# State-space long convolution with top-8 router scaling and expert bias

A Trainium2 kernel in raw Bass, and a series of changes to it. Each change is traced through the code, then its result is given.

The kernel handles 64 channels as 32 groups of two; `run` unrolls the first four groups, loops `Fori` over the next 24 and unrolls the rest with two trailing groups that empty the pipeline. GpSimd, vector and scalar engines build sine and exponential tables, the tensor engine turns them into filters in `filter_p`, and the sync queue writes these to DRAM and reads them back as Toeplitz tiles. Tiles and inputs are split into F32R high and low parts, and `convolve` sums three products per block into the two `y` tensors, which the vector engine masks into four `zs` slots. The router then makes logits in `logit_p`, folds and transposes them into `token_p`, takes a softmax with the top eight kept, and scales `zs` by `wsum_p` and adds `bias_p` before the residual and the store. All ordering between engines is by semaphores, most of whose thresholds follow the group number; `token_p`, `wsum_p` and `filter_p` share one PSUM bank, `bank_s`, while `logit_p` and `weight_p` share `bank_t`.

## The inputs

The reference program's inputs, by name, type and shape:

~~~text
x: float32 [128, 64, 1024]
itok_B_78_3631: int32 [128]
L0_cond_log_dt: float32 [64]
L0_cond_C: float32 [64, 64, 2]
L0_cond_log_A_real: float32 [64, 64]
L0_cond_A_imag: float32 [64, 64]
L0_cond_D: float32 [64]
L0_ffn_router_weight: float32 [64, 1024]
L0_ffn_router_bias: float32 [64]
L0_ffn_expert_bias: float32 [64, 1024]
~~~

## The kernel

This version passes the check below.

~~~python
from contextlib import ExitStack
import numpy as np
import concourse.bass as bass
from concourse import mybir
F32 = mybir.dt.float32
F32R = mybir.dt.float32r
I32 = mybir.dt.int32
ALU = mybir.AluOpType
ACT = mybir.ActivationFunctionType
P = 128
B, H, L = 128, 64, 1024
N, E, TOP = 64, 64, 8
NC = L // P
HALF = NC // 2
G = H // 2
UNROLL = 4
HB = 2 * UNROLL
NI, NA = 64, L // 64
NJ = NI + 2 * NA
ROW = P + L
ROUND = 1.5 * 2.0 ** 23
ROUND18 = 1.5 * 2.0 ** 5
TWO_PI = 6.283184
LOWEST = -3.4028235e38
LN2_HI, LN2_LO = 0.693359375, -2.12194440e-4
LOG2_E = 1.4426950408889634
def inverse_two_pi_parts():
    x = 1.0 / (2.0 * np.pi)
    c1 = np.round(x * 2 ** 14) / 2 ** 14
    c2 = np.round((x - c1) * 2 ** 26) / 2 ** 26
    return float(c1), float(c2), float(x - c1 - c2)
def build(nc, x, x_rev, lens, modes, d_skip, router, router_bias, expert_bias, steps, offsets, l_index,
          identity, fold, halves, out):
    ctx = ExitStack()
    with ctx:
        def sb(name, shape, dt=F32):
            return ctx.enter_context(nc.sbuf_tensor(name, shape, dt))
        def ps(name, shape):
            return ctx.enter_context(nc.psum_tensor(name, shape, F32))
        def sem(name):
            return ctx.enter_context(nc.semaphore(name))
        filters = nc.dram_tensor("filters", [H, ROW], F32, kind="Internal").ap()
        toeplitz = bass.AP(filters.tensor, filters.offset + 1, [[ROW, H], [1, P], [1, L]])
        xs = [sb(f"xs{i}", [P, NC, 2, B]) for i in range(2)]
        us = [sb(f"us{i}", [P, NC, 2, B]) for i in range(2)]
        u_hi = [sb(f"u_hi{i}", [P, NC, 2, B], F32R) for i in range(2)]
        u_lo = [sb(f"u_lo{i}", [P, NC, 2, B], F32R) for i in range(2)]
        toe = [sb(f"toe{i}", [P, L]) for i in range(4)]
        toe_hi = [sb(f"toe_hi{i}", [P, L], F32R) for i in range(2)]
        toe_lo = [sb(f"toe_lo{i}", [P, L], F32R) for i in range(2)]
        zs = [sb(f"zs{i}", [P, NC, 2, B]) for i in range(4)]
        mask = sb("mask", [P, NC, B])
        len_i = sb("len_i", [P, B], I32)
        len_f = sb("len_f", [P, B])
        l_idx = sb("l_idx", [P, NC])
        rwt = sb("rwt", [P, NC, E])
        rbias = sb("rbias", [P, 1])
        ebt = sb("ebt", [P, NC // 2, P])
        ident = sb("ident", [P, P])
        fold_sb = sb("fold_sb", [P, E])
        half_sb = sb("half_sb", [P, P])
        logit_t = sb("logit_t", [P, 2 * B])
        token = sb("token", [P, 2, E])
        top8 = sb("top8", [P, 2, TOP])
        neg_max = sb("neg_max", [P, 2])
        escore = sb("escore", [P, 2, E])
        esum = sb("esum", [P, 2])
        rsum = sb("rsum", [P, 2])
        dropped = sb("dropped", [P, 2, E])
        kept = sb("kept", [P, 2, E])
        weight2 = sb("weight2", [P, 2, 2, E])
        weight_t = sb("weight_t", [P, 2 * B])
        md = sb("md", [P, 5, H])
        dsk = sb("dsk", [1, H])
        st = sb("st", [P, NJ])
        off = sb("off", [P, NJ])
        cx = sb("cx", [P, 26, H])
        cb_hi = sb("cb_hi", [P, H], F32R)
        ci = sb("ci", [P, 2, H], I32)
        turn_hi = sb("turn_hi", [P, H])
        turn_lo = sb("turn_lo", [P, H])
        decay = sb("decay", [P, H])
        coef_own = sb("coef_own", [P, H])
        coef_oth = sb("coef_oth", [P, H])
        ph = sb("ph", [P, HB, NJ])
        ph_int = sb("ph_int", [P, HB, NJ])
        ph_lo = sb("ph_lo", [P, HB, NJ])
        dec = sb("dec", [P, HB, NI + NA])
        sn = sb("sn", [P, HB, NJ])
        ex = sb("ex", [P, HB, NI + NA])
        w_own = sb("w_own", [P, HB, NA])
        w_oth = sb("w_oth", [P, HB, NA])
        tab_v = sb("tab_v", [P, HB, NI])
        tab_w = sb("tab_w", [P, HB, NA])
        k_sb = sb("k_sb", [NA, 2, NI])
        zeros = sb("zeros", [H, P])
        y = [ps(f"y{i}", [P, NC, B]) for i in range(2)]
        bank_t = ps("bank_t", [P, 512])
        bank_s = ps("bank_s", [P, 512])
        bias_p = ps("bias_p", [P, 2, 2, 2 * B])
        logit_p = bank_t[:, 0:256]
        weight_p = bank_t[:, 256:512]
        token_p = bank_s[:, 0:128]
        wsum_p = bank_s[:, 128:384]
        filter_p = bank_s[0:NA, 384:512]
        x_loaded = [sem(f"x_loaded{i}") for i in range(2)]
        u_loaded = [sem(f"u_loaded{i}") for i in range(2)]
        toe_loaded = [sem(f"toe_loaded{i}") for i in range(4)]
        out_stored = [sem(f"out_stored{i}") for i in range(4)]
        modes_loaded = sem("modes_loaded")
        consts_loaded = sem("consts_loaded")
        zeros_made = sem("zeros_made")
        pad_written = sem("pad_written")
        filter_written = sem("filter_written")
        const_step = sem("const_step")
        const_hi = sem("const_hi")
        mask_ready = sem("mask_ready")
        tab_pool = sem("tab_pool")
        tab_dve = sem("tab_dve")
        tab_act = sem("tab_act")
        filter_mm = sem("filter_mm")
        k_copied = sem("k_copied")
        k_full = sem("k_full")
        toe_hi_ready = sem("toe_hi_ready")
        toe_lo_ready = sem("toe_lo_ready")
        u_hi_ready = sem("u_hi_ready")
        u_lo_ready = sem("u_lo_ready")
        conv_half = sem("conv_half")
        z_half = sem("z_half")
        logits_mm = sem("logits_mm")
        logit_t_ready = sem("logit_t_ready")
        token_mm = sem("token_mm")
        token_ready = sem("token_ready")
        max_step = sem("max_step")
        exp_done = sem("exp_done")
        drop_done = sem("drop_done")
        kept_step = sem("kept_step")
        weights_ready = sem("weights_ready")
        weight_mm = sem("weight_mm")
        weight_t_ready = sem("weight_t_ready")
        wsum_mm = sem("wsum_mm")
        bias_mm = sem("bias_mm")
        scaled = sem("scaled")
        mixed = sem("mixed")
        final = sem("final")
        block = ctx.enter_context(nc.Block())
        def run(eng, group, last):
            for g in range(UNROLL):
                group(g, 0, g)
            with eng.Fori(1, G // UNROLL - 1, 1) as it:
                for k in range(UNROLL):
                    group(it * UNROLL + k, it, k)
            for g in range(G - UNROLL, last):
                group(g, g // UNROLL, g % UNROLL)
        def there(g):
            return 0 <= g < G if isinstance(g, int) else True
        @block.sync
        def _(sp):
            sp.dma_start(md[:, :, :], modes).then_inc(modes_loaded, 16)
            sp.dma_start(st[:, :], steps).then_inc(modes_loaded, 16)
            sp.dma_start(off[:, :], offsets).then_inc(modes_loaded, 16)
            sp.dma_start(dsk[:, :], d_skip).then_inc(modes_loaded, 16)
            sp.dma_start(us[0][:, :, :, :], x_rev[0]).then_inc(u_loaded[0], 16)
            sp.dma_start(len_i[:, :], lens).then_inc(consts_loaded, 16)
            sp.dma_start(l_idx[:, :], l_index).then_inc(consts_loaded, 16)
            sp.dma_start(rwt[:, :, :], router).then_inc(consts_loaded, 16)
            sp.dma_start(rbias[:, :], router_bias).then_inc(consts_loaded, 16)
            sp.dma_start(ebt[:, :, :], expert_bias).then_inc(consts_loaded, 16)
            sp.dma_start(ident[:, :], identity).then_inc(consts_loaded, 16)
            sp.dma_start(fold_sb[:, :], fold).then_inc(consts_loaded, 16)
            sp.dma_start(half_sb[:, :], halves).then_inc(consts_loaded, 16)
            sp.dma_start(us[1][:, :, :, :], x_rev[1]).then_inc(u_loaded[1], 16)
            sp.wait_ge(zeros_made, 1)
            sp.dma_start(filters[:, 0:P], zeros[:, :]).then_inc(pad_written, 16)
            def write_filter(g):
                sp.wait_ge(k_full, g + 1)
                sp.dma_start(filters[bass.ts(g, 2), P:ROW].rearrange("s (a i) -> a s i", a=NA), k_sb[:, :, :])\
                  .then_inc(filter_written, 16)
            def load_toeplitz(g, k):
                for j in range(2):
                    slot = (2 * k + j) % 4
                    if not (isinstance(g, int) and g < 2):
                        sp.wait_ge(toe_lo_ready, 2 * g + j - 3)
                    if j == 0:
                        sp.wait_ge(filter_written, 16 * g + 16)
                    sp.dma_start(toe[slot][:, :], toeplitz[2 * g + j]).then_inc(toe_loaded[slot], 16)
            sp.wait_ge(pad_written, 16)
            write_filter(0)
            load_toeplitz(0, 0)
            write_filter(1)
            def group(g, it, k):
                if there(g + 1):
                    load_toeplitz(g + 1, k + 1)
                if there(g - 2):
                    for half in range(2):
                        sp.wait_ge(final, 2 * g - 3 + half)
                        cs = slice(half * HALF, (half + 1) * HALF)
                        sp.dma_start(out[g - 2].rearrange("p (c n) -> p c n", c=NC)[:, cs, :],
                                     zs[(k - 2) % 4][:, cs, :, :].rearrange("p c j b -> p c (j b)"))\
                          .then_inc(out_stored[(k - 2) % 4], 16)
                if there(g):
                    sp.dma_start(xs[k % 2][:, :, :, :], x[g]).then_inc(x_loaded[k % 2], 16)
                if there(g + 2):
                    sp.wait_ge(u_lo_ready, g + 1)
                    sp.dma_start(us[k % 2][:, :, :, :], x_rev[g + 2]).then_inc(u_loaded[k % 2], 16)
                    write_filter(g + 2)
            run(sp, group, G + 2)
            for i in range(4):
                sp.wait_ge(out_stored[i], 32 * (G // 4))
        @block.gpsimd
        def _(pool):
            nc.gpsimd.memset(zeros[:, :], 0.0).then_inc(zeros_made, 1)
            def tables(nb):
                hs = bass.ts(nb, HB)
                stb = st[:, :].unsqueeze(1).broadcast_to([P, HB, NJ])
                offb = off[:, :].unsqueeze(1).broadcast_to([P, HB, NJ])
                if not (isinstance(nb, int) and nb == 0):
                    pool.wait_ge(tab_dve, 10 * nb)
                pool.wait_ge(modes_loaded, 64)
                nc.gpsimd.tensor_tensor(ph[:, :, :], turn_hi[:, hs].unsqueeze(2).broadcast_to([P, HB, NJ]), stb,
                                        ALU.mult).then_inc(tab_pool, 1)
                pool.wait_ge(tab_pool, 4 * nb + 1)
                nc.gpsimd.tensor_tensor(ph[:, :, :], ph[:, :, :], offb, ALU.add).then_inc(tab_pool, 1)
                nc.gpsimd.tensor_tensor(ph_lo[:, :, :], turn_lo[:, hs].unsqueeze(2).broadcast_to([P, HB, NJ]), stb,
                                        ALU.mult).then_inc(tab_pool, 1)
                nc.gpsimd.tensor_tensor(dec[:, :, :],
                                        decay[:, hs].unsqueeze(2).broadcast_to([P, HB, NI + NA]),
                                        st[:, 0:NI + NA].unsqueeze(1).broadcast_to([P, HB, NI + NA]),
                                        ALU.mult).then_inc(tab_pool, 1)
            def residual(g, it, k, half):
                cs = slice(half * HALF, (half + 1) * HALF)
                pool.wait_ge(x_loaded[k % 2], 32 * it + 16 * (k // 2) + 16)
                pool.wait_ge(mixed, 2 * g + half + 1)
                nc.gpsimd.tensor_tensor(zs[k % 4][:, cs, :, :], zs[k % 4][:, cs, :, :], xs[k % 2][:, cs, :, :],
                                        ALU.add).then_inc(final, 1)
            def split_toeplitz(g, k, j):
                pool.wait_ge(toe_hi_ready, 2 * g + j + 1)
                nc.gpsimd.tensor_tensor(toe_lo[j][:, :], toe[(2 * k + j) % 4][:, :], toe_hi[j][:, :].bitcast(F32),
                                        ALU.subtract).then_inc(toe_lo_ready, 1)
            pool.wait_ge(const_step, 1000)
            tables(0)
            split_toeplitz(0, 0, 0)
            def group(g, it, k):
                if there(g):
                    split_toeplitz(g, k, 1)
                if there(g - 2):
                    residual(g - 2, it, k - 2, 0)
                if there(g + 1):
                    split_toeplitz(g + 1, k + 1, 0)
                if there(g - 2):
                    residual(g - 2, it, k - 2, 1)
                if k == 0 and there(g + UNROLL):
                    tables(it + 1)
            run(pool, group, G + 2)
        @block.scalar
        def _(act):
            def split(g, it, k):
                act.wait_ge(u_loaded[k % 2], 32 * it + 16 * (k // 2) + 16)
                if not (isinstance(g, int) and g < 2):
                    act.wait_ge(conv_half, 4 * g - 4)
                nc.scalar.activation(u_hi[k % 2][:, :, :, :], us[k % 2][:, :, :, :], ACT.Copy)\
                  .then_inc(u_hi_ready, 1)
            def tables(nb):
                act.wait_ge(tab_dve, 10 * nb + 5)
                nc.scalar.activation(sn[:, :, :], ph[:, :, :], ACT.Sin, scale=TWO_PI).then_inc(tab_act, 1)
                act.wait_ge(tab_pool, 4 * nb + 4)
                nc.scalar.activation(ex[:, :, :], dec[:, :, :], ACT.Exp).then_inc(tab_act, 1)
            def take_filter(g):
                if not (isinstance(g, int) and g == 0):
                    act.wait_ge(filter_written, 16 * g)
                act.wait_ge(filter_mm, g + 1)
                nc.scalar.activation(k_sb[:, :, :].rearrange("a j i -> a (j i)"), filter_p, ACT.Copy)\
                  .then_inc(k_copied, 1)
            def split_toeplitz(g, it, k, j):
                slot = (2 * k + j) % 4
                act.wait_ge(toe_loaded[slot], 32 * it + 16 * ((2 * k + j) // 4) + 16)
                if not (isinstance(g, int) and g == 0):
                    act.wait_ge(conv_half, 4 * g + 2 * j - 2)
                nc.scalar.activation(toe_hi[j][:, :], toe[slot][:, :], ACT.Copy).then_inc(toe_hi_ready, 1)
            act.wait_ge(const_hi, 1)
            nc.scalar.activation(cb_hi[:, :], cx[:, 0, :], ACT.Copy).then_inc(const_hi, 1)
            act.wait_ge(const_hi, 3)
            nc.scalar.activation(cx[:, 10, :], cx[:, 9, :], ACT.Sin, scale=TWO_PI).then_inc(const_hi, 1)
            nc.scalar.activation(cx[:, 11, :], cx[:, 9, :], ACT.Sin, scale=TWO_PI / 2).then_inc(const_hi, 1)
            split(0, 0, 0)
            tables(0)
            take_filter(0)
            take_filter(1)
            split_toeplitz(0, 0, 0, 0)
            act.wait_ge(consts_loaded, 128)
            def group(g, it, k):
                if there(g - 2):
                    act.wait_ge(weight_mm, g - 1)
                    if not (isinstance(g, int) and g == 2):
                        act.wait_ge(bias_mm, 2 * (g - 2))
                    nc.scalar.activation(weight_t[:, :], weight_p, ACT.Copy).then_inc(weight_t_ready, 1)
                if there(g):
                    split_toeplitz(g, it, k, 1)
                if there(g + 1):
                    split(g + 1, it, k + 1)
                if k == 1 and there(g + UNROLL - 1):
                    tables(it + 1)
                if there(g - 1):
                    act.wait_ge(logits_mm, g)
                    nc.scalar.activation(logit_t[:, :], logit_p, ACT.Identity, bias=rbias[:, 0:1])\
                      .then_inc(logit_t_ready, 1)
                if there(g - 1):
                    act.wait_ge(token_mm, g)
                    if not (isinstance(g, int) and g == 1):
                        act.wait_ge(weights_ready, g - 1)
                    nc.scalar.activation(token[:, :, :].rearrange("p j e -> p (j e)"), token_p, ACT.Copy)\
                      .then_inc(token_ready, 1)
                if there(g + 2):
                    take_filter(g + 2)
                if there(g + 1):
                    split_toeplitz(g + 1, it, k + 1, 0)
                if there(g - 1):
                    act.wait_ge(max_step, 3 * g)
                    for j in range(2):
                        ins = nc.scalar.activation(escore[:, j, :], token[:, j, :], ACT.Exp,
                                                   bias=neg_max[:, j:j + 1], accum_out=esum[:, j:j + 1])
                    ins.then_inc(exp_done, 1)
            run(act, group, G + 2)
        @block.vector
        def _(dve):
            steps_done = [0]
            def link(ins):
                steps_done[0] += 1
                ins.then_inc(const_step, 1)
                dve.wait_ge(const_step, steps_done[0])
            def tt(o, a, b, op):
                link(nc.vector.tensor_tensor(o, a, b, op))
            def ts(o, a, s1, s2, op0, op1):
                link(nc.vector.tensor_scalar(o, a, s1, s2, op0, op1))
            def stt(o, a, s, b, op0, op1):
                link(nc.vector.scalar_tensor_tensor(o, a, s, b, op0, op1))
            def exp_parts(xin, k, r, q, scale_int):
                ts(k, xin, LOG2_E, ROUND, ALU.mult, ALU.add)
                ts(k, k, ROUND, None, ALU.subtract, ALU.bypass)
                ts(k, k, -126.0, 127.0, ALU.max, ALU.min)
                stt(r, k, -LN2_HI, xin, ALU.mult, ALU.add)
                stt(r, k, -LN2_LO, r, ALU.mult, ALU.add)
                ts(scale_int, k, 127.0, 2.0 ** 23, ALU.add, ALU.mult)
                ts(q, r, 1.0 / 5040, None, ALU.mult, ALU.bypass)
                for c in (1.0 / 720, 1.0 / 120, 1.0 / 24, 1.0 / 6, 0.5, 1.0):
                    stt(q, q, c, r, ALU.add, ALU.mult)
            c = [cx[:, i, :] for i in range(26)]
            dve.wait_ge(modes_loaded, 64)
            pair = cx[:, 12:14, :]
            exp_parts(md[:, 0:2, :], cx[:, 14:16, :], cx[:, 16:18, :], cx[:, 18:20, :], ci[:, :, :])
            stt(pair, cx[:, 18:20, :], 1.0, ci[:, :, :].bitcast(F32), ALU.add, ALU.mult)
            dt, are, aim = cx[:, 12, :], cx[:, 13, :], md[:, 2, :]
            tt(c[0], aim, dt, ALU.mult)
            stt(decay[:, :], are, -1.0, dt, ALU.mult, ALU.mult)
            dve.sem_inc(const_hi, 1)
            c1, c2, c3 = inverse_two_pi_parts()
            dve.wait_ge(const_hi, 2)
            bh = cb_hi[:, :].bitcast(F32)
            tt(c[1], c[0], bh, ALU.subtract)
            ts(c[2], bh, c1, None, ALU.mult, ALU.bypass)
            ts(c[3], c[2], ROUND, ROUND, ALU.add, ALU.subtract)
            tt(c[2], c[2], c[3], ALU.subtract)
            ts(c[4], c[1], c1, None, ALU.mult, ALU.bypass)
            ts(c[5], bh, c2, None, ALU.mult, ALU.bypass)
            tt(c[3], c[2], c[4], ALU.add)
            tt(c[3], c[3], c[5], ALU.add)
            ts(turn_hi[:, :], c[3], ROUND18, ROUND18, ALU.add, ALU.subtract)
            tt(c[2], c[2], turn_hi[:, :], ALU.subtract)
            tt(c[2], c[2], c[4], ALU.add)
            tt(c[2], c[2], c[5], ALU.add)
            stt(c[2], bh, c3, c[2], ALU.mult, ALU.add)
            stt(turn_lo[:, :], c[1], c2, c[2], ALU.mult, ALU.add)
            tt(c[8], turn_hi[:, :], turn_lo[:, :], ALU.add)
            ts(c[7], c[8], ROUND, ROUND, ALU.add, ALU.subtract)
            tt(c[9], c[8], c[7], ALU.subtract)
            dve.sem_inc(const_hi, 1)
            exp_parts(decay[:, :], c[14], c[15], c[16], ci[:, 0, :])
            two_k = ci[:, 0, :].bitcast(F32)
            stt(c[17], c[16], 1.0, two_k, ALU.add, ALU.mult)
            tt(c[18], c[16], two_k, ALU.mult)
            stt(c[18], two_k, -1.0, c[18], ALU.add, ALU.add)
            dve.wait_ge(const_hi, 5)
            stt(c[19], c[11], -2.0, c[11], ALU.mult, ALU.mult)
            tt(c[20], c[19], c[17], ALU.mult)
            tt(c[20], c[20], c[18], ALU.add)
            tt(c[21], c[17], c[10], ALU.mult)
            tt(c[1], md[:, 3, :], c[20], ALU.mult)
            tt(c[2], md[:, 4, :], c[21], ALU.mult)
            tt(c[1], c[1], c[2], ALU.subtract)
            tt(c[2], md[:, 3, :], c[21], ALU.mult)
            tt(c[3], md[:, 4, :], c[20], ALU.mult)
            tt(c[2], c[2], c[3], ALU.add)
            tt(c[4], are, are, ALU.mult)
            tt(c[5], aim, aim, ALU.mult)
            tt(c[4], c[4], c[5], ALU.add)
            link(nc.vector.reciprocal(c[4], c[4]))
            tt(c[5], c[2], aim, ALU.mult)
            tt(c[6], c[1], are, ALU.mult)
            tt(c[5], c[5], c[6], ALU.subtract)
            tt(c[22], c[5], c[4], ALU.mult)
            tt(c[5], c[2], are, ALU.mult)
            tt(c[6], c[1], aim, ALU.mult)
            tt(c[5], c[5], c[6], ALU.add)
            tt(c[23], c[5], c[4], ALU.mult)
            ts(coef_own[0:N, :], cx[0:N, 22, :], 2.0, None, ALU.mult, ALU.bypass)
            ts(coef_own[N:P, :], cx[N:P, 22, :], -2.0, None, ALU.mult, ALU.bypass)
            ts(coef_oth[:, :], c[23], 2.0, None, ALU.mult, ALU.bypass)
            dve.sem_inc(const_step, 1000 - steps_done[0])
            def tables(nb, part):
                hs = bass.ts(nb, HB)
                def done(n):
                    dve.wait_ge(tab_dve, 10 * nb + n)
                if part == 0:
                    dve.wait_ge(tab_pool, 4 * nb + 3)
                    nc.vector.tensor_scalar(ph_int[:, :, :], ph[:, :, :], ROUND, ROUND, ALU.add, ALU.subtract)\
                      .then_inc(tab_dve, 1)
                    done(1)
                    nc.vector.tensor_tensor(ph[:, :, :], ph[:, :, :], ph_int[:, :, :], ALU.subtract)\
                      .then_inc(tab_dve, 1)
                    done(2)
                    nc.vector.tensor_tensor(ph[:, :, :], ph[:, :, :], ph_lo[:, :, :], ALU.add)\
                      .then_inc(tab_dve, 1)
                    done(3)
                    nc.vector.tensor_scalar(ph_int[:, :, :], ph[:, :, :], ROUND, ROUND, ALU.add, ALU.subtract)\
                      .then_inc(tab_dve, 1)
                    done(4)
                    nc.vector.tensor_tensor(ph[:, :, :], ph[:, :, :], ph_int[:, :, :], ALU.subtract)\
                      .then_inc(tab_dve, 1)
                else:
                    dve.wait_ge(tab_act, 2 * nb + 2)
                    if not (isinstance(nb, int) and nb == 0):
                        dve.wait_ge(filter_mm, UNROLL * nb)
                    nc.vector.tensor_tensor(tab_v[:, :, :], sn[:, :, 0:NI], ex[:, :, 0:NI], ALU.mult)\
                      .then_inc(tab_dve, 1)
                    nc.vector.tensor_tensor(w_own[:, :, :], sn[:, :, NI:NI + NA],
                                            coef_own[:, hs].unsqueeze(2).broadcast_to([P, HB, NA]), ALU.mult)\
                      .then_inc(tab_dve, 1)
                    nc.vector.tensor_tensor(w_oth[:, :, :], sn[:, :, NI + NA:NJ],
                                            coef_oth[:, hs].unsqueeze(2).broadcast_to([P, HB, NA]), ALU.mult)\
                      .then_inc(tab_dve, 1)
                    done(8)
                    nc.vector.tensor_tensor(w_own[:, :, :], w_own[:, :, :], w_oth[:, :, :], ALU.add)\
                      .then_inc(tab_dve, 1)
                    done(9)
                    nc.vector.tensor_tensor(tab_w[:, :, :], w_own[:, :, :], ex[:, :, NI:NI + NA], ALU.mult)\
                      .then_inc(tab_dve, 1)
            def add_skip(g):
                dve.wait_ge(k_copied, g + 1)
                nc.vector.tensor_tensor(k_sb[0:1, :, 0], k_sb[0:1, :, 0], dsk[0:1, bass.ts(g, 2)], ALU.add)\
                  .then_inc(k_full, 1)
            def split(g, k):
                dve.wait_ge(u_hi_ready, g + 1)
                nc.vector.tensor_tensor(u_lo[k % 2][:, :, :, :], us[k % 2][:, :, :, :],
                                        u_hi[k % 2][:, :, :, :].bitcast(F32), ALU.subtract)\
                  .then_inc(u_lo_ready, 1)
            def masked(g, it, k, j, half):
                cs = slice(half * HALF, (half + 1) * HALF)
                if j == 0 and half == 0 and not (isinstance(g, int) and g < 4):
                    dve.wait_ge(out_stored[k], 32 * it)
                dve.wait_ge(conv_half, 4 * g + 2 * j + half + 1)
                nc.vector.tensor_tensor(zs[k][:, cs, j, :], y[j][:, cs, :], mask[:, cs, :], ALU.mult)\
                  .then_inc(z_half, 1)
            def softmax(g):
                dve.wait_ge(token_ready, g + 1)
                if there(g + 3):
                    add_skip(g + 3)
                for j in range(2):
                    nc.vector.max(top8[:, j, :], token[:, j, :]).then_inc(max_step, 1)
                dve.wait_ge(max_step, 3 * g + 2)
                nc.vector.tensor_scalar(neg_max[:, :], top8[:, :, 0], -1.0, None, ALU.mult, ALU.bypass)\
                  .then_inc(max_step, 1)
                for j in range(2):
                    ins = nc.vector.match_replace(out=dropped[:, j, :], in_to_replace=top8[:, j, :],
                                                  in_values=token[:, j, :], imm_value=LOWEST)
                ins.then_inc(drop_done, 1)
                dve.wait_ge(exp_done, g + 1)
                nc.vector.reciprocal(rsum[:, :], esum[:, :]).then_inc(kept_step, 1)
                dve.wait_ge(drop_done, g + 1)
                nc.vector.scalar_tensor_tensor(kept[:, :, :], dropped[:, :, :], LOWEST, escore[:, :, :],
                                               ALU.is_equal, ALU.mult).then_inc(kept_step, 1)
                dve.wait_ge(kept_step, 2 * g + 2)
                if not (isinstance(g, int) and g == 0):
                    dve.wait_ge(weight_mm, g)
                nc.vector.tensor_tensor(weight2[:, :, :, :], kept[:, :, :].unsqueeze(2).broadcast_to([P, 2, 2, E]),
                                        rsum[:, :].unsqueeze(2).unsqueeze(3).broadcast_to([P, 2, 2, E]), ALU.mult)\
                  .then_inc(weights_ready, 1)
            def scale(g, k):
                dve.wait_ge(wsum_mm, g + 1)
                nc.vector.tensor_tensor(zs[k % 4][:, :, :, :].rearrange("p c j b -> p c (j b)"),
                                        zs[k % 4][:, :, :, :].rearrange("p c j b -> p c (j b)"),
                                        wsum_p.unsqueeze(1).broadcast_to([P, NC, 2 * B]), ALU.mult)\
                  .then_inc(scaled, 1)
            def mix(g, k, half):
                cs = slice(half * HALF, (half + 1) * HALF)
                dve.wait_ge(bias_mm, 2 * g + half + 1)
                if half == 0:
                    dve.wait_ge(scaled, g + 1)
                zv = zs[k % 4][:, cs, :, :].rearrange("p (q t) j b -> p q t (j b)", t=2)
                nc.vector.tensor_tensor(zv, zv, bias_p[:, :, :, :].rearrange("p t q n -> p q t n"), ALU.add)\
                  .then_inc(mixed, 1)
            tables(0, 0)
            tables(0, 1)
            split(0, 0)
            add_skip(0)
            add_skip(1)
            dve.wait_ge(consts_loaded, 128)
            nc.vector.tensor_copy(len_f[:, :], len_i[:, :]).then_inc(mask_ready, 1)
            dve.wait_ge(mask_ready, 1)
            for cc in range(NC):
                nc.vector.tensor_scalar(mask[:, cc, :], len_f[:, :], l_idx[:, cc:cc + 1], None, ALU.is_gt,
                                        ALU.bypass).then_inc(mask_ready, 1)
            dve.wait_ge(mask_ready, 1 + NC)
            def group(g, it, k):
                if there(g):
                    masked(g, it, k, 0, 0)
                if there(g - 2):
                    scale(g - 2, k - 2)
                    mix(g - 2, k - 2, 0)
                if there(g):
                    masked(g, it, k, 0, 1)
                if there(g - 2):
                    mix(g - 2, k - 2, 1)
                if there(g + 1):
                    split(g + 1, k + 1)
                if there(g + UNROLL - k):
                    if k == 0:
                        tables(it + 1, 0)
                    if k == 2:
                        tables(it + 1, 1)
                if there(g):
                    masked(g, it, k, 1, 0)
                if there(g - 1):
                    softmax(g - 1)
                elif there(g + 2):
                    add_skip(g + 2)
                if there(g):
                    masked(g, it, k, 1, 1)
            run(dve, group, G + 2)
        @block.tensor
        def _(pe):
            def filters_of(g, it, k):
                pe.wait_ge(tab_dve, 10 * (it + k // UNROLL) + 10)
                if not (isinstance(g, int) and g == 0):
                    pe.wait_ge(k_copied, g)
                for j in range(2):
                    hb = 2 * (k % UNROLL) + j
                    ins = nc.tensor.matmul(filter_p[:, j * NI:(j + 1) * NI], tab_w[:, hb, :], tab_v[:, hb, :],
                                           start=True, stop=True)
                ins.then_inc(filter_mm, 1)
            def convolve(g, it, k, j, half):
                first = HALF * half
                if half == 0:
                    pe.wait_ge(toe_lo_ready, 2 * g + j + 1)
                    if j == 0:
                        pe.wait_ge(u_lo_ready, g + 1)
                if not (isinstance(g, int) and g == 0):
                    pe.wait_ge(z_half, 4 * g + 2 * j + half - 3)
                parts = ((toe_hi[j], u_hi[k % 2]), (toe_hi[j], u_lo[k % 2]), (toe_lo[j], u_hi[k % 2]))
                work = [(0, 0)] + [(d, p) for d in range(1, first + HALF) for p in range(3)] + [(0, 1), (0, 2)]
                for n, (d, p) in enumerate(work):
                    tile, u = parts[p]
                    lo, hi = max(first, d), first + HALF
                    ins = nc.tensor.matmul(y[j][:, lo:hi, :], tile[:, d * P:(d + 1) * P],
                                           u[:, lo - d:hi - d, j, :], start=(n == 0), stop=(n == len(work) - 1))
                ins.then_inc(conv_half, 1)
            def logits(g, k):
                pe.wait_ge(z_half, 4 * g + 4)
                if not (isinstance(g, int) and g == 0):
                    pe.wait_ge(logit_t_ready, g)
                for q in range(NC // 2):
                    for odd in range(2):
                        ins = nc.tensor.matmul(logit_p[odd * E:(odd + 1) * E, :], rwt[:, 2 * q + odd, :],
                                               zs[k % 4][:, 2 * q + odd, :, :], start=(q == 0),
                                               stop=(q == NC // 2 - 1))
                ins.then_inc(logits_mm, 1)
            def tokens(g):
                pe.wait_ge(logit_t_ready, g + 1)
                pe.wait_ge(k_copied, min(g + 3, G) if isinstance(g, int) else g + 3)
                if not (isinstance(g, int) and g == 0):
                    pe.wait_ge(token_ready, g)
                for j in range(2):
                    ins = nc.tensor.matmul(token_p[:, j * E:(j + 1) * E], logit_t[:, j * B:(j + 1) * B],
                                           fold_sb[:, :], start=True, stop=True)
                ins.then_inc(token_mm, 1)
            def weights(g):
                pe.wait_ge(weights_ready, g + 1)
                if not (isinstance(g, int) and g == 0):
                    pe.wait_ge(weight_t_ready, g)
                for j in range(2):
                    ins = nc.tensor.transpose(weight_p[:, j * B:(j + 1) * B],
                                              weight2[:, j, :, :].rearrange("p t e -> p (t e)"), ident[:, :])
                ins.then_inc(weight_mm, 1)
            def bias(g, half):
                if half == 0:
                    pe.wait_ge(token_ready, g + 1)
                    pe.wait_ge(k_copied, min(g + 4, G) if isinstance(g, int) else g + 4)
                    pe.wait_ge(weight_t_ready, g + 1)
                    if not (isinstance(g, int) and g == 0):
                        pe.wait_ge(mixed, 2 * g)
                    nc.tensor.matmul(wsum_p, half_sb[:, :], weight_t[:, :], start=True, stop=True)\
                      .then_inc(wsum_mm, 1)
                else:
                    pe.wait_ge(mixed, 2 * g + 1)
                for q in range(2):
                    for odd in range(2):
                        rows = slice(odd * E, (odd + 1) * E)
                        ins = nc.tensor.matmul(bias_p[:, odd, q, :], ebt[rows, 2 * half + q, :],
                                               weight_t[rows, :], start=True, stop=True)
                ins.then_inc(bias_mm, 1)
            filters_of(0, 0, 0)
            filters_of(1, 0, 1)
            pe.wait_ge(consts_loaded, 128)
            def group(g, it, k):
                if there(g):
                    convolve(g, it, k, 0, 0)
                if there(g - 2):
                    bias(g - 2, 0)
                if there(g):
                    convolve(g, it, k, 0, 1)
                if there(g - 2):
                    bias(g - 2, 1)
                if there(g - 1):
                    logits(g - 1, k - 1)
                if there(g):
                    convolve(g, it, k, 1, 0)
                if there(g + 2):
                    filters_of(g + 2, it, k + 2)
                if there(g - 1):
                    tokens(g - 1)
                if there(g):
                    convolve(g, it, k, 1, 1)
                if there(g - 1):
                    weights(g - 1)
            run(pe, group, G + 2)
def kernel(x, itok_B_78_3631, L0_cond_log_dt, L0_cond_C, L0_cond_log_A_real, L0_cond_A_imag, L0_cond_D,
           L0_ffn_router_weight, L0_ffn_router_bias, L0_ffn_expert_bias):
    import concourse.bacc as bacc
    from concourse.bass_utils import run_bass_kernel_spmd
    f32 = np.float32
    x, length = np.asarray(x), np.asarray(itok_B_78_3631)
    log_dt, c_in = np.asarray(L0_cond_log_dt), np.asarray(L0_cond_C)
    log_a, a_im, d = np.asarray(L0_cond_log_A_real), np.asarray(L0_cond_A_imag), np.asarray(L0_cond_D)
    rw, rb, eb = (np.asarray(a) for a in (L0_ffn_router_weight, L0_ffn_router_bias, L0_ffn_expert_bias))
    def twice(a):
        return np.concatenate([a.T, a.T], axis=0)
    modes = np.stack([np.broadcast_to(log_dt, (P, H)), twice(log_a), twice(a_im), twice(c_in[:, :, 0]),
                      twice(c_in[:, :, 1])], axis=1)
    steps = np.concatenate([np.arange(NI), NI * np.arange(NA), NI * np.arange(NA)])
    cosine_first = np.repeat([0.25, 0.0], N)[:, None]
    offsets = np.concatenate([np.broadcast_to(cosine_first, (P, NI + NA)),
                              np.broadcast_to(0.25 - cosine_first, (P, NA))], axis=1)
    by_group = x.reshape(B, G, 2, NC, P).transpose(1, 4, 3, 2, 0)
    sent = {
        "x": by_group.reshape(G, P, 2 * L),
        "x_rev": by_group[:, ::-1].reshape(G, P, 2 * L),
        "lens": np.broadcast_to(length, (P, B)),
        "modes": modes,
        "d_skip": d.reshape(1, H),
        "router": rw.reshape(E, NC, P).transpose(2, 1, 0),
        "router_bias": np.concatenate([rb, np.zeros(E, rb.dtype)]).reshape(P, 1),
        "expert_bias": eb.reshape(E, NC // 2, 2, P).transpose(2, 0, 1, 3).reshape(P, NC // 2, P),
        "steps": np.broadcast_to(steps, (P, NJ)).astype(f32),
        "offsets": offsets.astype(f32),
        "l_index": (np.arange(P)[:, None] + P * np.arange(NC)[None, :]).astype(f32),
        "identity": np.eye(P, dtype=f32),
        "fold": np.concatenate([np.eye(E, dtype=f32)] * 2, axis=0),
        "halves": np.full((P, P), 0.5, f32),
    }
    sent = {name: np.ascontiguousarray(a) for name, a in sent.items()}
    nc = bacc.Bacc("TRN2", target_bir_lowering=False, num_devices=1)
    aps = {name: nc.dram_tensor(f"in_{name}", a.shape, mybir.dt.from_np(a.dtype), kind="ExternalInput").ap()
           for name, a in sent.items()}
    out = nc.dram_tensor("out_dram", (G, P, 2 * L), F32, kind="ExternalOutput").ap()
    build(nc, out=out, **aps)
    result = run_bass_kernel_spmd(nc, [{f"in_{name}": a for name, a in sent.items()}], core_ids=[0])
    got = result.results[0]["out_dram"]
    return got.reshape(G, P, NC, 2, B).transpose(4, 0, 3, 2, 1).reshape(B, H, L)
~~~

## The check

Each version is built for the chip and then run in the instruction-level simulator with its race detector on. The run must end, and the outputs must be finite and agree with the reference within bounds. A version can fail by a data race (a PSUM bank conflict among them), a semaphore race, a deadlock, NaN or inf, wrong values, a read of memory that it has not written, or a refusal by the build. The simulator fills memory that was never written with NaN and refuses most reads of bytes that still belong to an earlier tile.

## Change 1, to the kernel above

~~~diff
--- before.py
+++ after.py
@@ -465,7 +465,7 @@
                 if there(g + 3):
                     add_skip(g + 3)
                 for j in range(2):
-                    nc.vector.max(top8[:, j, :], token[:, j, :]).then_inc(max_step, 1)
+                    nc.vector.max(top8[:, j, :], token_p[:, j * E:(j + 1) * E]).then_inc(max_step, 1)
                 dve.wait_ge(max_step, 3 * g + 2)
                 nc.vector.tensor_scalar(neg_max[:, :], top8[:, :, 0], -1.0, None, ALU.mult, ALU.bypass)\
                   .then_inc(max_step, 1)
~~~

The change makes `nc.vector.max` in `softmax` read the router logits from `token_p` in PSUM instead of from the SBUF copy `token`. Two things are to be checked: whether the tensor engine leaves `bank_s` alone from the `token_ready` increment until both `max` instructions have finished, and whether the scalar engine's reads of `bank_s`, `take_filter` included, are over before `max` starts.

In tensor group g+1 the order is `filters_of(g + 3)`, `tokens(g)`, `convolve`, `weights(g)`. The next tensor write to `bank_s` is the `wsum_p` matmul of `bias(g, 0)` in group g+2, behind `pe.wait_ge(weight_t_ready, g + 1)`. That count needs `weight_mm` at g+1, which needs `weights_ready` at g+1. The vector engine gives that increment after `dve.wait_ge(max_step, 3 * g + 2)`, so both `max` instructions have finished. Matmuls complete in program order, so `filters_of(g + 3)` and `tokens(g)` are over before `token_ready` is given.

The scalar engine reads `bank_s` twice in group g+1. The Copy of `token_p` ends with `token_ready` at g+1, on which `softmax(g)` waits. `take_filter(g + 3)` ends with `k_copied` at g+4, on which `add_skip(g + 3)` waits before `max`. For g of 29 to 31 neither call exists. The next scalar read, the Copy of group g+1's logits, waits for `weights_ready` at g+1. The Trainium skill, "PSUM — Partial Sum Buffer", lets VectorE read float32 there, so `top8` receives the values that `token` holds.

Verdict: it passes the check.

Result: the version passed the check.

## Change 2, to the kernel above

~~~diff
--- before.py
+++ after.py
@@ -316,8 +316,10 @@
                     split_toeplitz(g + 1, it, k + 1, 0)
                 if there(g - 1):
                     act.wait_ge(max_step, 3 * g)
+                    if not (isinstance(g, int) and g == 1):
+                        act.wait_ge(weights_ready, g - 1)
                     for j in range(2):
-                        ins = nc.scalar.activation(escore[:, j, :], token[:, j, :], ACT.Exp,
+                        ins = nc.scalar.activation(escore[:, j, :], token_p[:, j * E:(j + 1) * E], ACT.Exp,
                                                    bias=neg_max[:, j:j + 1], accum_out=esum[:, j:j + 1])
                     ins.then_inc(exp_done, 1)
             run(act, group, G + 2)
@@ -461,7 +463,7 @@
                 nc.vector.tensor_tensor(zs[k][:, cs, j, :], y[j][:, cs, :], mask[:, cs, :], ALU.mult)\
                   .then_inc(z_half, 1)
             def softmax(g):
-                dve.wait_ge(token_ready, g + 1)
+                dve.wait_ge(token_mm, g + 1)
                 if there(g + 3):
                     add_skip(g + 3)
                 for j in range(2):
~~~

The change makes the scalar engine's Exp read `token_p` in place of `token`, adds a `weights_ready` wait before it, and makes `softmax` wait on `token_mm` in place of `token_ready`. Two things are to be checked: whether the copy into `token` is complete before `nc.vector.max` reads it in every group, the last ones included, and whether `token_p` stays unwritten until Exp has read it.

The scalar Copy in group g+1 writes `token` after `token_mm` reaches g+1. `softmax(g)` now waits for that same count and then reads `token` with `nc.vector.max`. While `there(g + 3)` is true, `add_skip(g + 3)` also waits for `k_copied` at g+4, given by `take_filter(g + 3)`, which follows the Copy on the scalar queue. So up to g = 28 the copy comes first.

In group 30 the vector engine runs `softmax(29)`. `there(32)` is false, so there is no `add_skip`, and `max` goes as soon as `token_mm` is 30. The Copy is released by `token_mm` at 30 and `weights_ready` at 29, and the latter was given by `softmax(28)`, before this `max`. Nothing orders the write of `token` against the read; `max` can read group 28's logits while the Copy overwrites them.

The second place holds. The next tensor write to `bank_s` after `tokens(29)` is in `bias(29, 0)`, behind `weight_t_ready` at 30, which needs `weights_ready` at 30 and so `exp_done` at 30. The race on `token` decides.

Verdict: it fails with a data race.

Result: the version failed with a data race.

~~~text
RaceCondition: Single-core race (core 0)
WRITE(token) without proper synchronization with prior op READ(token) which is DVE instruction #670, but this WRITE is only synchronized with DVE instructions through #665.
Prior Instruction I-1767 : DVE Max wait:S[token_mm]>=30 out=[dt.float32@top8_set:[[16, 128], [1, 8]]] in=[dt.float32@token_set:[[128, 128], [1, 64]]]  update:S[max_step]++1
Current Instruction I-1010 : ACT Activation wait:S[weights_ready]>=29 out=[dt.float32@token_set:[[128, 128], [1, 128]]] in=[dt.float32@bank_s_set:[[512, 128], [1, 128]], 0, 1, 0] func=ActivationFunctionType.Copy  update:S[token_ready]++1
~~~

## Change 3, to the kernel above

~~~diff
--- before.py
+++ after.py
@@ -471,7 +471,7 @@
                   .then_inc(max_step, 1)
                 for j in range(2):
                     ins = nc.vector.match_replace(out=dropped[:, j, :], in_to_replace=top8[:, j, :],
-                                                  in_values=token[:, j, :], imm_value=LOWEST)
+                                                  in_values=token_p[:, j * E:(j + 1) * E], imm_value=LOWEST)
                 ins.then_inc(drop_done, 1)
                 dve.wait_ge(exp_done, g + 1)
                 nc.vector.reciprocal(rsum[:, :], esum[:, :]).then_inc(kept_step, 1)
@@ -575,9 +575,8 @@
                 ins.then_inc(logits_mm, 1)
             def tokens(g):
                 pe.wait_ge(logit_t_ready, g + 1)
-                pe.wait_ge(k_copied, min(g + 3, G) if isinstance(g, int) else g + 3)
-                if not (isinstance(g, int) and g == 0):
-                    pe.wait_ge(token_ready, g)
+                if not (isinstance(g, int) and g == 0):
+                    pe.wait_ge(weights_ready, g)
                 for j in range(2):
                     ins = nc.tensor.matmul(token_p[:, j * E:(j + 1) * E], logit_t[:, j * B:(j + 1) * B],
                                            fold_sb[:, :], start=True, stop=True)
~~~

The change makes `match_replace` read `token_p` instead of `token`, and in `tokens` drops the `k_copied` wait and replaces the `token_ready` wait with one on `weights_ready`. Two things are to be checked: whether `take_filter` has finished reading `filter_p` before `tokens` writes the same bank, and whether `token_p` keeps its group's logits, with no other engine in `bank_s`, until `match_replace` finishes.

In tensor group g+1, `filters_of(g + 3)` stands before `tokens(g)` and waits for `k_copied` at g+3, so `take_filter(g + 2)` has finished reading `filter_p`. For g of 29 to 31 that call is absent, but `weights_ready` at g is at least 29, and `softmax(28)` gave the 29th only after `add_skip(31)` saw `k_copied` at 32. `take_filter(g + 3)` stands behind the Copy that waits for `tokens(g)`. The new wait cannot block: `weights(g - 1)` in tensor group g already waited for `weights_ready` at g.

`match_replace` in `softmax(g)` follows `token_ready` at g+1 and, where a filter remains, `k_copied` at g+4, so both scalar reads of `bank_s` are over. Exp reads `token` in SBUF. The next scalar read, the following Copy, waits for `weights_ready` at g+1. The next tensor write, `wsum_p` in `bias(g, 0)`, waits for `weight_t_ready` at g+1, which needs that same count. The vector engine gives it after `dve.wait_ge(drop_done, g + 1)`, so `token_p` keeps group g's logits until `match_replace` ends.

Verdict: it passes the check.

Result: the version passed the check.
